# A change to a kernel

A Trainium2 kernel in Tile for eight cores. Each change is traced through the code before it is run; then its result is given, and at the end why.

## The inputs

From the reference program:

~~~python
kernel_name = 'mk_adj_preln_d2_adj_256_6af9d3'
~~~

The reference program's inputs, by name, type and shape, before any split over the cores:

~~~text
x: bfloat16 [128, 128, 256]
adj: bfloat16 [128, 128, 128]
L0_gnn_weight: bfloat16 [256, 256]
L0_gnn_bias: bfloat16 [256]
L1_gnn_fc_w: bfloat16 [256, 2048]
L1_gnn_fc_b: bfloat16 [2048]
L1_gnn_q_w: bfloat16 [256, 1]
L1_gnn_q_b: bfloat16 [1]
L1_gnn_k_w: bfloat16 [256, 1]
L1_gnn_k_b: bfloat16 [1]
L1_gnn_fp_w: bfloat16 [2048, 256]
L1_gnn_fp_b: bfloat16 [256]
~~~

## The kernel

This version passes the check below. Lines that stand in the diff are not repeated here, as marked.

~~~python
# ... lines 1 to 3 stand in the diff
from concourse import mybir
from concourse.masks import make_identity
ACT = mybir.ActivationFunctionType
OP = mybir.AluOpType
AX = mybir.AxisListType
F32 = mybir.dt.float32
BF = mybir.dt.bfloat16
# ... lines 11 to 16 stand in the diff
ALL8 = ("core_a", "core_b", "hbm")
def input_shard_spec():
    return {
        "x": (ALL8, None, None),
        "adj": (ALL8, None, None),
        "L1_gnn_fc_w": (None, ALL8),
        "L1_gnn_fc_b": (ALL8,),
        "L1_gnn_fp_w": (ALL8, None),
    }
def kernel(tc, ins, outs):
    nc = tc.nc
    x, adj, out = ins["x"], ins["adj"], outs[0]
    groups = [list(range(8))]
    MQ = D + 2
    MC = D + 4
    PS = bass.MemoryType.PSUM
    with (
        tc.tile_pool(name="const", bufs=1) as cp,
        tc.tile_pool(name="io", bufs=1) as io,
        tc.tile_pool(name="work", bufs=2) as wk,
# ... lines 37 to 48 stand in the diff
        w0 = cp.tile([P, 2, D], BF, name="w0")
# ... lines 50 to 73 stand in the diff
        maskh = cp.tile([P, H, P], BF, name="maskh")
        mg = cp.tile([P, GS], F32, name="mg")
        mh = cp.tile([P, H], F32, name="mh")
        b0h = cp.tile([P, D], BF, name="b0h")
        fks = [cp.tile([P, 2, P], BF, name=f"fk{i}") for i in range(2)]
        rsns = [cp.tile([P, P], BF, name=f"rsn{i}") for i in range(2)]
        nhalf = cp.tile([P, GS], F32, name="nhalf")
        nc.gpsimd.memset(nhalf[:], -0.5)
        for i in range(2):
            nc.gpsimd.memset(fks[i][:], 0.0)
            nc.gpsimd.memset(rsns[i][:], 0.0)
        def consts():
            nc.vector.reduce_sum(out=mg[:], in_=ident[:, 0:GS * H].rearrange("p (g h) -> p g h", h=H), axis=AX.X)
            nc.vector.reduce_sum(out=mh[:], in_=ident[:, 0:GS * H].rearrange("p (g h) -> p h g", h=H), axis=AX.X)
            nc.vector.tensor_copy(maskg[:], mg[:].unsqueeze(2).to_broadcast([P, GS, P]))
            nc.vector.tensor_copy(maskh[:], mh[:].unsqueeze(2).to_broadcast([P, H, P]))
        fct = cp.tile([P, 2, D], BF, name="fct")
        fcbb = cp.tile([P, 2, P], BF, name="fcbb")
        msg = cp.tile([P, 2, MC], BF, name="msg")
# ... lines 93 to 105 stand in the diff
                    nc.tensor.matmul(
                        pm[:, 0:MQ], fct[:, dc, s * P:(s + 1) * P], fpx[:, dc, :], start=dc == 0, stop=dc == 1)
                for dc in range(2):
                    nc.tensor.matmul(
                        pm[:, MQ:MQ + 1], fpx[:, dc, s * P:(s + 1) * P], fcb[:, dc:dc + 1],
                        start=dc == 0, stop=dc == 1)
                for dc in range(2):
                    nc.tensor.matmul(
# ... lines 114 to 119 stand in the diff
                    mall[:].rearrange("p r s c -> p r (s c)"), msg[:].rearrange("p s c -> p (s c)"),
                    remote_sem=recv, repeat="R p f -> S p R f")
                cc.wait_inc(recv, inc, acquire=[mall[:]])
        def bias_qk():
            nc.vector.tensor_tensor(
                out=bqk[:], in0=mall[:, :, :, MC - 1], in1=qkb[:].unsqueeze(1).to_broadcast([P, H, 2]), op=OP.add)
        def bias_row():
            cbc = cp.tile([P, 2], F32, name="cbc")
            nc.vector.reduce_sum(out=cbc[:], in_=mall[:, :, :, MQ].rearrange("p h c -> p c h"), axis=AX.X)
            nc.vector.tensor_tensor(out=cbc[:], in0=cbc[:], in1=fpbc[:], op=OP.add)
            cbb = cp.tile([P, 2, P], BF, name="cbb")
            nc.vector.tensor_copy(cbb[:], cbc[:].unsqueeze(2).to_broadcast([P, 2, P]))
            pcb = ps.tile([P, D], F32, name="pcb", tag="sm")
            for oc in range(2):
# ... lines 134 to 197 stand in the diff
                    nc.tensor.matmul(
                        pa[:, j, ic, :], s["r1"][:, 2 * pr + j, ic * P:(ic + 1) * P], s["adjt"][:, 2 * pr + j, :],
# ... lines 200 to 209 stand in the diff
                    nc.tensor.matmul(
# ... lines 211 to 221 stand in the diff
                out=s["r2"][:, g, :], in0=s["x1"][:, g, :], scalar1=s["mv2"][:, g, 0:1], scalar2=0.0,
# ... lines 223 to 335 stand in the diff
            for ic in range(2):
                nc.tensor.matmul(
                    pv[:], s["r2t"][:, g, ic, :], mall[:, 2 * hp:2 * hp + 2, ic, 0:D],
# ... lines 339 to 350 stand in the diff
            for h in range(H):
                nc.tensor.matmul(
# ... lines 353 to 358 stand in the diff
            t = st[G]["t", pr]
# ... lines 360 to 371 stand in the diff
                inc = cc.remote_dma_broadcast_einops(
                    ev[:].rearrange("p r g d -> p r (g d)"), s["o", pr][:].rearrange("p g d -> p (g d)"),
# ... lines 374 to 404 stand in the diff
            at(t + 0.7, b_exp, G)
# ... lines 406 to 426 stand in the diff
                    tt = t + 0.8 + step * g + 1.2
                    at(tt, c_t, G, g // 2)
                    at(tt + 0.6, c_tanh, G, g // 2)
# ... lines 430 to 448 stand in the diff
                stage_b(k + 1, t, 1.1)
                stage_v(k + 1, t + 1.8, 0.9)
# ... lines 451 to 459 stand in the diff
~~~

## The check

Each version is built for the chip and then run in the instruction-level simulator with its race detector on. The run must end, and the outputs must be finite and agree with the reference within bounds. A version can fail by a data race, a semaphore race, a deadlock, NaN or inf, wrong values, a read of memory that it has not written, or a refusal by the build. The simulator fills memory that was never written with NaN and refuses most reads of bytes that still belong to an earlier tile. Tile gives a tile its slot at its first write; tiles of one tag take their slots in the order in which the code first writes them, while other ready work may be reordered; a deadlock over slots is found when the kernel is built.

## Change 1, to the kernel above

~~~diff
--- before.py
+++ after.py
@@ -1,3 +1,4 @@
+import contextlib
 import numpy as np
 import concourse.bass as bass
 import concourse.tile as tile
@@ -11,6 +12,8 @@
 P = 128
 NG = 16
 GS = 4
+SIZES = [2, 4, 4, 4, 2]
+STARTS = [0, 2, 6, 10, 14]
 H = 8
 D = 256
 SHIFT = 39.6
@@ -37,12 +40,14 @@
         tc.tile_pool(name="dram", bufs=2, space=bass.MemoryType.DRAM) as dp,
         tc.tile_pool(name="ps", bufs=1, space=PS) as ps,
     ):
-        NW = NG // GS
+        NW = len(SIZES)
         xv = x.rearrange("g n d -> n g d")
         av = adj.rearrange("g n m -> n g m")
         ov = out.rearrange("(r g) n d -> n r g d", r=8)
-        xs = [io.tile([P, GS, D], BF, name=f"x{G}") for G in range(NW)]
-        ads = [io.tile([P, GS, P], BF, name=f"a{G}") for G in range(NW)]
+        xs = [io.tile([P, SIZES[G], D], BF, name=f"x{G}") for G in range(NW)]
+        ads = [io.tile([P, SIZES[G], P], BF, name=f"a{G}") for G in range(NW)]
+        def gsl(G):
+            return slice(STARTS[G], STARTS[G] + SIZES[G])
         fcw = cp.tile([P, 2, D], BF, name="fcw")
         fpx = cp.tile([P, 2, MQ], BF, name="fpx")
         fcb = cp.tile([P, 2], BF, name="fcb")
@@ -50,24 +55,24 @@
         b0 = cp.tile([P, D], BF, name="b0")
         fpbc = cp.tile([P, 2], BF, name="fpbc")
         qkb = cp.tile([P, 2], BF, name="qkb")
-        nc.sync.dma_start(out=ads[0][:], in_=av[:, 0:GS, :])
+        nc.sync.dma_start(out=ads[0][:], in_=av[:, gsl(0), :])
         nc.scalar.dma_start(out=fpx[:, :, D:D + 1], in_=ins["L1_gnn_q_w"].rearrange("(c p) d -> p c d", p=P))
-        nc.sync.dma_start(out=xs[0][:], in_=xv[:, 0:GS, :])
+        nc.sync.dma_start(out=xs[0][:], in_=xv[:, gsl(0), :])
         nc.scalar.dma_start(out=fpx[:, :, D + 1:D + 2], in_=ins["L1_gnn_k_w"].rearrange("(c p) d -> p c d", p=P))
         nc.sync.dma_start(out=fcw[:], in_=ins["L1_gnn_fc_w"].rearrange("(c p) d -> p c d", p=P))
         nc.scalar.dma_start(out=fcb[:], in_=ins["L1_gnn_fc_b"].rearrange("(c p) -> p c", p=P))
         nc.sync.dma_start(out=fpx[:, :, 0:D], in_=ins["L1_gnn_fp_w"].rearrange("(c p) d -> p c d", p=P))
         nc.sync.dma_start(out=w0[:], in_=ins["L0_gnn_weight"].rearrange("(c p) d -> p c d", p=P))
         nc.sync.dma_start(out=b0[:], in_=ins["L0_gnn_bias"][:].unsqueeze(0).to_broadcast([P, D]))
-        nc.sync.dma_start(out=xs[1][:], in_=xv[:, GS:2 * GS, :])
-        nc.sync.dma_start(out=ads[1][:], in_=av[:, GS:2 * GS, :])
+        nc.sync.dma_start(out=xs[1][:], in_=xv[:, gsl(1), :])
+        nc.sync.dma_start(out=ads[1][:], in_=av[:, gsl(1), :])
         nc.sync.dma_start(out=fpbc[:], in_=ins["L1_gnn_fp_b"].rearrange("(c p) -> p c", p=P))
         nc.sync.dma_start(out=qkb[:, 0:1], in_=ins["L1_gnn_q_b"][:].unsqueeze(0).to_broadcast([P, 1]))
         nc.sync.dma_start(out=qkb[:, 1:2], in_=ins["L1_gnn_k_b"][:].unsqueeze(0).to_broadcast([P, 1]))
         def loads_late():
             for G in range(2, NW):
-                nc.sync.dma_start(out=xs[G][:], in_=xv[:, G * GS:(G + 1) * GS, :])
-                nc.sync.dma_start(out=ads[G][:], in_=av[:, G * GS:(G + 1) * GS, :])
+                nc.sync.dma_start(out=xs[G][:], in_=xv[:, gsl(G), :])
+                nc.sync.dma_start(out=ads[G][:], in_=av[:, gsl(G), :])
         ident = cp.tile([P, P], BF, name="ident")
         make_identity(nc, ident[:])
         maskg = cp.tile([P, GS, P], BF, name="maskg")
@@ -93,13 +98,14 @@
         mall = cp.tile([P, 8, 2, MC], BF, name="mall")
         cb = cp.tile([P, D], F32, name="cb")
         bqk = cp.tile([P, H, 2], F32, name="bqk")
-        def fold():
-            ptw = ps.tile([P, 2, D], BF, name="ptw", tag="tp")
+        def fold_t():
+            ptw = ps.tile([P, 2, D], BF, name="ptw", tag="y", bufs=2)
             for dc in range(2):
                 for ic in range(2):
                     nc.tensor.transpose(ptw[:, dc, ic * P:(ic + 1) * P], fcw[:, ic, dc * P:(dc + 1) * P], ident[:])
             nc.scalar.activation(fct[:], ptw[:], ACT.Copy)
             nc.scalar.activation(fcbb[:], fcb[:].unsqueeze(2).to_broadcast([P, 2, P]), ACT.Copy)
+        def fold_m():
             for s in range(2):
                 pm = ps.tile([P, MC], F32, name="pm", tag="v", bufs=2)
                 for dc in range(2):
@@ -114,6 +120,7 @@
                         pm[:, MQ + 1:MC], fcbb[:, dc, :], fpx[:, dc, D + s:D + s + 1],
                         start=dc == 0, stop=dc == 1)
                 nc.scalar.activation(msg[:, s, :], pm[:], ACT.Copy)
+        def fold_send():
             with tc.collective(replica_groups=groups, shared_outs=[mall[:]], sems=1) as cc:
                 (recv,) = cc.sems
                 inc = cc.remote_dma_broadcast_einops(
@@ -134,64 +141,92 @@
                 nc.tensor.matmul(pcb[:, oc * P:(oc + 1) * P], cbb[:, oc, :], ident[:], start=True, stop=True)
             nc.vector.tensor_copy(cb[:], pcb[:])
         st = [dict() for _ in range(NW)]
+        def a_amax(G):
+            s = st[G]
+            amax = s["amax"] = wk.tile([P, SIZES[G]], F32, name="amax", bufs=3)
+            nc.vector.reduce_max(out=amax[:], in_=ads[G][:], axis=AX.X)
         def a_stats(G):
-            s = st[G]
-            xg, ag = xs[G], ads[G]
-            bn = wk.tile([P, GS, 6], F32, name="bn1")
-            mv = wk.tile([P, GS, 2], F32, name="mv1")
-            rs1 = s["rs1"] = wk.tile([P, GS], F32, name="rs1")
-            r1 = s["r1"] = wk.tile([P, GS, D], BF, name="r1")
-            amax = s["amax"] = wk.tile([P, GS], F32, name="amax", bufs=3)
-            nc.vector.reduce_max(out=amax[:], in_=ag[:], axis=AX.X)
-            for g in range(GS + 1):
-                if g < GS:
+            a_amax(G)
+            a_stats_x(G)
+            a_rs1(G)
+        def a_rs1(G):
+            s = st[G]
+            rs1 = s["rs1"] = wk.tile([P, SIZES[G]], F32, name="rs1")
+            nc.gpsimd.tensor_scalar(out=rs1[:], in0=s["mv"][:, :, 1], scalar1=1e-5, scalar2=None, op0=OP.add)
+            nc.gpsimd.tensor_tensor(out=rs1[:], in0=rs1[:], in1=nhalf[:, 0:SIZES[G]], op=OP.pow)
+        def a_stats_x(G):
+            s = st[G]
+            n = SIZES[G]
+            xg = xs[G]
+            bn = wk.tile([P, n, 6], F32, name="bn1")
+            mv = s["mv"] = wk.tile([P, n, 2], F32, name="mv1")
+            r1 = s["r1"] = wk.tile([P, n, D], BF, name="r1")
+            for g in range(n + 1):
+                if g < n:
                     nc.vector.bn_stats(bn[:, g, :], xg[:, g, :])
                 if g:
                     nc.vector.bn_aggr(mv[:, g - 1, :], bn[:, g - 1, :])
-            for g in range(GS):
+            for g in range(n):
                 nc.vector.tensor_scalar(
                     out=r1[:, g, :], in0=xg[:, g, :], scalar1=mv[:, g, 0:1], scalar2=0.0,
                     op0=OP.subtract, op1=OP.max)
-            nc.gpsimd.tensor_scalar(out=rs1[:], in0=mv[:, :, 1], scalar1=1e-5, scalar2=None, op0=OP.add)
-            nc.gpsimd.tensor_tensor(out=rs1[:], in0=rs1[:], in1=nhalf[:], op=OP.pow)
-        def a_prep(G):
-            s = st[G]
-            dd = wk.tile([P, GS, P], F32, name="dd", bufs=1)
+        def a_dd(G):
+            s = st[G]
+            n = SIZES[G]
+            s["dd"] = dd = wk.tile([P, n, P], F32, name="dd", bufs=1)
             nc.gpsimd.tensor_tensor(
-                out=dd[:], in0=ads[G][:], in1=s["amax"][:].unsqueeze(2).to_broadcast([P, GS, P]), op=OP.subtract)
-            is1 = s["is1"] = wk.tile([P, GS], F32, name="is1", bufs=3)
-            gt1 = s["gt1"] = wk.tile([P, GS], F32, name="gt1", bufs=3)
+                out=dd[:], in0=ads[G][:], in1=s["amax"][:].unsqueeze(2).to_broadcast([P, n, P]), op=OP.subtract)
+        def a_ab(G):
+            s = st[G]
+            ab = s["ab"] = wk.tile([P, SIZES[G], P], BF, name="ab")
+            nc.scalar.activation(ab[:], s["dd"][:], ACT.Exp, scale=1e7)
+        def a_xb(G):
+            s = st[G]
+            n = SIZES[G]
+            is1 = s["is1"] = wk.tile([P, n], F32, name="is1", bufs=3)
+            gt1 = s["gt1"] = wk.tile([P, n], F32, name="gt1", bufs=3)
             nc.gpsimd.tensor_scalar(out=is1[:], in0=s["amax"][:], scalar1=1.0, scalar2=None, op0=OP.is_equal)
             nc.gpsimd.tensor_scalar(
                 out=gt1[:], in0=s["amax"][:], scalar1=1.0, scalar2=float(np.exp(SHIFT)), op0=OP.is_gt, op1=OP.mult)
-            xb = s["xb"] = wk.tile([P, GS, D], BF, name="xb")
+            xb = s["xb"] = wk.tile([P, n, D], BF, name="xb")
             nc.gpsimd.tensor_tensor(
-                out=xb[:], in0=xs[G][:], in1=b0h[:].unsqueeze(1).to_broadcast([P, GS, D]), op=OP.add)
-            ab = s["ab"] = wk.tile([P, GS, P], BF, name="ab")
-            nc.scalar.activation(ab[:], dd[:], ACT.Exp, scale=1e7)
+                out=xb[:], in0=xs[G][:], in1=b0h[:].unsqueeze(1).to_broadcast([P, n, D]), op=OP.add)
+        def a_prep(G):
+            a_dd(G)
+            a_xb(G)
+            a_ab(G)
         def a_tr(G):
             s = st[G]
-            pt = s["pt"] = ps.tile([P, 2, GS, P], BF, name="pt", tag="tp")
-            for g in range(GS):
+            n = SIZES[G]
+            pt = s["pt"] = ps.tile([P, 2, n, P], BF, name="pt", tag="tp")
+            for g in range(n):
                 nc.tensor.transpose(pt[:, 0, g, :], ads[G][:, g, :], ident[:])
-            for g in range(GS):
+        def a_tr2(G):
+            s = st[G]
+            n = SIZES[G]
+            pt = s["pt"]
+            for g in range(n):
                 nc.tensor.transpose(pt[:, 1, g, :], s["ab"][:, g, :], ident[:])
-        def a_trev(G):
-            s = st[G]
-            adjt = s["adjt"] = wk.tile([P, GS, P], BF, name="adjt")
-            nc.vector.tensor_tensor(
-                out=adjt[:], in0=s["pt"][:, 0], in1=s["rs1"][:].unsqueeze(2).to_broadcast([P, GS, P]), op=OP.mult)
-            abt = s["abt"] = wk.tile([P, GS, P], BF, name="abt", bufs=3)
+        def a_abt(G):
+            s = st[G]
+            abt = s["abt"] = wk.tile([P, SIZES[G], P], BF, name="abt", bufs=3)
             nc.scalar.activation(abt[:], s["pt"][:, 1], ACT.Copy)
-            s["x1"] = wk.tile([P, GS, D], BF, name="x1", bufs=3)
-            s["r2"] = wk.tile([P, GS, D], BF, name="r2")
-            s["bn2"] = wk.tile([P, GS, 6], F32, name="bn2")
-            s["mv2"] = wk.tile([P, GS, 2], F32, name="mv2")
-            s["rs2"] = wk.tile([P, GS], F32, name="rs2", bufs=3)
-            s["r2t"] = wk.tile([P, GS, 2, P], BF, name="r2t")
-            s["hb"] = wk.tile([P, GS, D], F32, name="hb", bufs=3)
+        def a_adjt(G):
+            s = st[G]
+            n = SIZES[G]
+            adjt = s["adjt"] = wk.tile([P, n, P], BF, name="adjt")
+            nc.vector.tensor_tensor(
+                out=adjt[:], in0=s["pt"][:, 0], in1=s["rs1"][:].unsqueeze(2).to_broadcast([P, n, P]), op=OP.mult)
+            s["x1"] = wk.tile([P, n, D], BF, name="x1", bufs=3)
+            s["r2"] = wk.tile([P, n, D], BF, name="r2")
+            s["bn2"] = wk.tile([P, n, 6], F32, name="bn2")
+            s["mv2"] = wk.tile([P, n, 2], F32, name="mv2")
+            s["rs2"] = wk.tile([P, n], F32, name="rs2", bufs=3)
+            s["r2t"] = wk.tile([P, n, 2, P], BF, name="r2t")
+            s["hb"] = wk.tile([P, n, D], F32, name="hb", bufs=3)
         def a_pa(G, pr):
             s = st[G]
+            n = SIZES[G]
             pa = s["pa", pr] = ps.tile([P, 2, 2, P], F32, name="pa", tag="l0", bufs=2)
             for j in range(2):
                 for ic in range(2):
@@ -200,10 +235,12 @@
                         start=True, stop=True)
         def a_aht(G, pr):
             s = st[G]
+            n = SIZES[G]
             aht = s["aht", pr] = wk.tile([P, 2, 2, P], BF, name="aht")
             nc.scalar.activation(aht[:], s["pa", pr][:], ACT.Copy)
         def a_po(G, pr):
             s = st[G]
+            n = SIZES[G]
             po = s["po", pr] = ps.tile([P, 2, D], F32, name="po", tag="l0", bufs=2)
             for j in range(2):
                 for ic in range(2):
@@ -211,11 +248,13 @@
                         po[:, j, :], s["aht", pr][:, j, ic, :], w0[:, ic, :], start=ic == 0, stop=ic == 1)
         def a_x1(G, pr):
             s = st[G]
+            n = SIZES[G]
             nc.vector.tensor_tensor(
                 out=s["x1"][:, 2 * pr:2 * pr + 2, :], in0=s["po", pr][:], in1=s["xb"][:, 2 * pr:2 * pr + 2, :],
                 op=OP.add)
         def a_ln2(G, g):
             s = st[G]
+            n = SIZES[G]
             nc.vector.bn_stats(s["bn2"][:, g, :], s["x1"][:, g, :])
             nc.vector.bn_aggr(s["mv2"][:, g, :], s["bn2"][:, g, :])
             nc.vector.tensor_scalar(
@@ -223,113 +262,129 @@
                 op0=OP.subtract, op1=OP.max)
         def a_rs2(G):
             s = st[G]
+            n = SIZES[G]
             nc.gpsimd.tensor_scalar(out=s["rs2"][:], in0=s["mv2"][:, :, 1], scalar1=1e-5, scalar2=None, op0=OP.add)
-            nc.gpsimd.tensor_tensor(out=s["rs2"][:], in0=s["rs2"][:], in1=nhalf[:], op=OP.pow)
+            nc.gpsimd.tensor_tensor(out=s["rs2"][:], in0=s["rs2"][:], in1=nhalf[:, 0:n], op=OP.pow)
         def a_pr2(G, pr):
             s = st[G]
+            n = SIZES[G]
             pr2 = s["pr2", pr] = ps.tile([P, 2, 2, P], BF, name="pr2", tag="tp")
             for j in range(2):
                 for ic in range(2):
                     nc.tensor.transpose(pr2[:, j, ic, :], s["r2"][:, 2 * pr + j, ic * P:(ic + 1) * P], ident[:])
         def a_r2t(G, pr):
             s = st[G]
+            n = SIZES[G]
             nc.scalar.activation(s["r2t"][:, 2 * pr:2 * pr + 2], s["pr2", pr][:], ACT.Copy)
         def a_hb(G):
             s = st[G]
-            for g in range(GS):
+            n = SIZES[G]
+            for g in range(n):
                 nc.gpsimd.tensor_scalar(
                     out=s["hb"][:, g, :], in0=s["r2"][:, g, :], scalar1=s["rs2"][:, g:g + 1], scalar2=0.0,
                     op0=OP.mult, op1=OP.add)
             nc.gpsimd.tensor_tensor(
-                out=s["hb"][:], in0=s["hb"][:], in1=cb[:].unsqueeze(1).to_broadcast([P, GS, D]), op=OP.add)
+                out=s["hb"][:], in0=s["hb"][:], in1=cb[:].unsqueeze(1).to_broadcast([P, n, D]), op=OP.add)
         def b_pq(G):
             s = st[G]
-            pq = s["pq"] = ps.tile([P, GS, H, 2], F32, name="pq", tag="sm")
-            for g in range(GS):
+            n = SIZES[G]
+            pq = s["pq"] = ps.tile([P, n, H, 2], F32, name="pq", tag="sm")
+            for g in range(n):
                 for ic in range(2):
                     nc.tensor.matmul(
                         pq[:, g], s["r2t"][:, g, ic, :], mall[:, :, ic, D:MQ], start=ic == 0, stop=ic == 1)
         def b_kq(G):
             s = st[G]
-            kq = s["kq"] = wk.tile([P, GS, H, 2], F32, name="kq")
+            n = SIZES[G]
+            kq = s["kq"] = wk.tile([P, n, H, 2], F32, name="kq")
             nc.vector.tensor_tensor(
                 out=kq[:].rearrange("p g h t -> p g (h t)"), in0=s["pq"][:].rearrange("p g h t -> p g (h t)"),
-                in1=s["rs2"][:].unsqueeze(2).to_broadcast([P, GS, 2 * H]), op=OP.mult)
+                in1=s["rs2"][:].unsqueeze(2).to_broadcast([P, n, 2 * H]), op=OP.mult)
             nc.vector.tensor_tensor(
                 out=kq[:].rearrange("p g h t -> p g (h t)"), in0=kq[:].rearrange("p g h t -> p g (h t)"),
-                in1=bqk[:].rearrange("p h t -> p (h t)").unsqueeze(1).to_broadcast([P, GS, 2 * H]), op=OP.add)
+                in1=bqk[:].rearrange("p h t -> p (h t)").unsqueeze(1).to_broadcast([P, n, 2 * H]), op=OP.add)
         def b_exp(G):
             s = st[G]
+            n = SIZES[G]
             fk, kq = fks[G % 2], s["kq"]
-            e01 = s["e01"] = wk.tile([P, GS, H], F32, name="e01")
-            eq = s["eq"] = wk.tile([P, GS, H], F32, name="eq")
+            e01 = s["e01"] = wk.tile([P, n, H], F32, name="e01")
+            eq = s["eq"] = wk.tile([P, n, H], F32, name="eq")
             nc.scalar.activation(e01[:], kq[:, :, :, 1], ACT.Exp, scale=0.01)
             nc.scalar.activation(eq[:], kq[:, :, :, 0], ACT.Exp, scale=0.99)
             nc.scalar.activation(
-                fk[:, 0, 0:GS * H].rearrange("p (g h) -> p g h", h=H), kq[:, :, :, 1], ACT.Exp, scale=0.99)
+                fk[:, 0, 0:n * H].rearrange("p (g h) -> p g h", h=H), kq[:, :, :, 1], ACT.Exp, scale=0.99)
         def b_fk(G):
             s = st[G]
+            n = SIZES[G]
             fk, eq = fks[G % 2], s["eq"]
-            gsc = s["gsc"] = wk.tile([P, GS, H], F32, name="gsc")
-            nc.vector.tensor_tensor(
-                out=gsc[:], in0=s["e01"][:], in1=s["rs2"][:].unsqueeze(2).to_broadcast([P, GS, H]), op=OP.mult)
-            nc.vector.tensor_tensor(
-                out=eq[:], in0=eq[:], in1=s["is1"][:].unsqueeze(2).to_broadcast([P, GS, H]), op=OP.mult)
-            nc.vector.tensor_tensor(
-                out=fk[:, 1, 0:GS * H].rearrange("p (g h) -> p g h", h=H), in0=eq[:],
-                in1=s["gt1"][:].unsqueeze(2).to_broadcast([P, GS, H]), op=OP.add)
-            e01b = s["e01b"] = wk.tile([P, GS, H], BF, name="e01b")
+            gsc = s["gsc"] = wk.tile([P, n, H], F32, name="gsc")
+            nc.vector.tensor_tensor(
+                out=gsc[:], in0=s["e01"][:], in1=s["rs2"][:].unsqueeze(2).to_broadcast([P, n, H]), op=OP.mult)
+            nc.vector.tensor_tensor(
+                out=eq[:], in0=eq[:], in1=s["is1"][:].unsqueeze(2).to_broadcast([P, n, H]), op=OP.mult)
+            nc.vector.tensor_tensor(
+                out=fk[:, 1, 0:n * H].rearrange("p (g h) -> p g h", h=H), in0=eq[:],
+                in1=s["gt1"][:].unsqueeze(2).to_broadcast([P, n, H]), op=OP.add)
+            e01b = s["e01b"] = wk.tile([P, n, H], BF, name="e01b")
             nc.gpsimd.tensor_copy(e01b[:], s["e01"][:])
         def b_pf(G):
             s = st[G]
+            n = SIZES[G]
             pf = s["pf"] = ps.tile([P, 2, P], BF, name="pf", tag="tp")
             for j in range(2):
                 nc.tensor.transpose(pf[:, j, :], fks[G % 2][:, j, :], ident[:])
         def b_lr(G):
             s = st[G]
-            lk = s["lk"] = wk.tile([P, GS, P], BF, name="lk")
-            nc.vector.tensor_tensor(
-                out=lk[:], in0=maskg[:], in1=s["pf"][:, 0:1, :].to_broadcast([P, GS, P]), op=OP.mult)
+            n = SIZES[G]
+            lk = s["lk"] = wk.tile([P, n, P], BF, name="lk")
+            nc.vector.tensor_tensor(
+                out=lk[:], in0=maskg[:, 0:n, :], in1=s["pf"][:, 0:1, :].to_broadcast([P, n, P]), op=OP.mult)
             rf = s["rf"] = wk.tile([P, H, P], BF, name="rf")
             nc.vector.tensor_tensor(
                 out=rf[:], in0=maskh[:], in1=s["pf"][:, 1:2, :].to_broadcast([P, H, P]), op=OP.mult)
-            s["en"] = wk.tile([P, GS, H, P], BF, name="en")
-            s["psm"] = ps.tile([P, GS, H], F32, name="psm", tag="sm")
+            s["en"] = wk.tile([P, n, H, P], BF, name="en")
+            s["psm"] = ps.tile([P, n, H], F32, name="psm", tag="sm")
         def b_py(G, g, hh):
             s = st[G]
+            n = SIZES[G]
             py = s["py", g, hh] = ps.tile([P, 4, P], F32, name="py", tag="y", bufs=2)
             nc.tensor.matmul(py[:], s["lk"][:, g, :], s["rf"][:, 4 * hh:4 * hh + 4, :], start=True, stop=True)
         def b_en(G, g, hh):
             s = st[G]
+            n = SIZES[G]
             nc.vector.scalar_tensor_tensor(
                 out=s["en"][:, g, 4 * hh:4 * hh + 4, :], in0=s["py", g, hh][:], scalar=1.0,
                 in1=s["abt"][:, g:g + 1, :].to_broadcast([P, 4, P]), op0=OP.max, op1=OP.mult)
         def b_sum(G, g):
             s = st[G]
+            n = SIZES[G]
             for h in range(H):
                 nc.tensor.matmul(
                     s["psm"][:, g, h:h + 1], s["en"][:, g, h, :], s["e01b"][:, g, h:h + 1], start=True, stop=True)
         def b_rs(G):
             s = st[G]
+            n = SIZES[G]
             rsn = rsns[G % 2]
             with nc.allow_low_precision(reason="softmax reciprocal feeds a bf16 matmul operand"):
-                nc.vector.reciprocal(rsn[:, 0:GS * H], s["psm"][:].rearrange("p g h -> p (g h)"))
+                nc.vector.reciprocal(rsn[:, 0:n * H], s["psm"][:].rearrange("p g h -> p (g h)"))
             pn = ps.tile([P, P], BF, name="pn", tag="sm")
             nc.tensor.transpose(pn[:], rsn[:], ident[:])
-            rst = wk.tile([GS * H, P], BF, name="rst")
-            nc.vector.tensor_copy(rst[:], pn[0:GS * H, :])
-            rd = dp.tile([GS * H, P], BF, name="rd")
+            rst = wk.tile([n * H, P], BF, name="rst")
+            nc.vector.tensor_copy(rst[:], pn[0:n * H, :])
+            rd = dp.tile([n * H, P], BF, name="rd")
             nc.sync.dma_start(out=rd[:], in_=rst[:])
-            rsb = s["rsb"] = wk.tile([P, GS, H * P], BF, name="rsb", bufs=1)
+            rsb = s["rsb"] = wk.tile([P, n, H * P], BF, name="rsb", bufs=1)
             nc.sync.dma_start(
                 out=rsb[:].rearrange("p g f -> p (g f)"),
-                in_=rd[:].rearrange("a b -> (a b)").unsqueeze(0).to_broadcast([P, GS * H * P]))
+                in_=rd[:].rearrange("a b -> (a b)").unsqueeze(0).to_broadcast([P, n * H * P]))
         def b_norm(G, g):
             s = st[G]
+            n = SIZES[G]
             e = s["en"][:, g].rearrange("p h n -> p (h n)")
             nc.vector.tensor_tensor(out=e, in0=e, in1=s["rsb"][:, g], op=OP.mult)
         def v_mm(G, g, hp):
             s = st[G]
+            n = SIZES[G]
             if hp == 0:
                 s["v", g] = wk.tile([P, H, D], BF, name="v", bufs=8)
             pv = s["pv", g, hp] = ps.tile([P, 2, D], F32, name="pv", tag="v", bufs=2)
@@ -339,12 +394,14 @@
                     start=ic == 0, stop=ic == 1)
         def v_ev(G, g, hp):
             s = st[G]
+            n = SIZES[G]
             for k in range(2):
                 h = 2 * hp + k
                 nc.scalar.activation(
                     s["v", g][:, h, :], s["pv", g, hp][:, k, :], ACT.Copy, scale=s["gsc"][:, g, h:h + 1])
         def c_av(G, g):
             s = st[G]
+            n = SIZES[G]
             pr, j = divmod(g, 2)
             if j == 0:
                 s["pav", pr] = ps.tile([P, 2, D], F32, name="pav", tag="l0", bufs=2)
@@ -353,6 +410,7 @@
                     s["pav", pr][:, j, :], s["en"][:, g, h, :], s["v", g][:, h, :], start=h == 0, stop=h == H - 1)
         def c_t(G, pr):
             s = st[G]
+            n = SIZES[G]
             t = s["t", pr] = wk.tile([P, 2, D], F32, name="t")
             nc.vector.tensor_tensor(out=t[:], in0=s["pav", pr][:], in1=s["hb"][:, 2 * pr:2 * pr + 2, :], op=OP.add)
         def c_tanh(G, pr):
@@ -360,12 +418,14 @@
             nc.scalar.activation(t[:], t[:], ACT.Tanh, scale=0.5)
         def c_o(G, pr):
             s = st[G]
+            n = SIZES[G]
             o = s["o", pr] = wk.tile([P, 2, D], BF, name="o", bufs=3)
             nc.vector.scalar_tensor_tensor(
                 out=o[:], in0=s["t", pr][:], scalar=0.5, in1=s["x1"][:, 2 * pr:2 * pr + 2, :],
                 op0=OP.mult, op1=OP.add)
         def c_send(G, pr):
             s = st[G]
+            n = SIZES[G]
             ev = s["ev", pr] = io.tile([P, 8, 2, D], BF, name="ev", bufs=4)
             with tc.collective(replica_groups=groups, shared_outs=[ev[:]], sems=1) as cc:
                 (recv,) = cc.sems
@@ -374,31 +434,30 @@
                     remote_sem=recv, repeat="R p f -> S p R f")
                 cc.wait_inc(recv, inc, acquire=[ev[:]])
         def c_out(G, pr):
-            idx = G * 2 + pr
+            idx = STARTS[G] + 2 * pr
             for j in range(2):
-                nc.sync.dma_start(out=ov[:, :, 2 * idx + j, :], in_=st[G]["ev", pr][:, :, j, :])
+                nc.sync.dma_start(out=ov[:, :, idx + j, :], in_=st[G]["ev", pr][:, :, j, :])
         events = []
         def at(t, fn, *a):
             events.append((t, len(events), fn, a))
         def stage_a(G, t):
+            np_ = SIZES[G] // 2
             at(t, a_tr, G)
-            at(t + 0.6, a_trev, G)
-            at(t + 1.5, a_pa, G, 0)
-            at(t + 1.8, a_aht, G, 0)
-            at(t + 2.0, a_pa, G, 1)
-            at(t + 2.5, a_aht, G, 1)
-            at(t + 2.9, a_po, G, 0)
-            at(t + 3.4, a_x1, G, 0)
-            at(t + 3.6, a_po, G, 1)
-            at(t + 4.1, a_x1, G, 1)
-            for g in range(GS):
-                at(t + 4.2 + 0.6 * g, a_ln2, G, g)
-            at(t + 5.6, a_pr2, G, 0)
-            at(t + 6.0, a_r2t, G, 0)
-            at(t + 6.6, a_rs2, G)
-            at(t + 7.0, a_pr2, G, 1)
-            at(t + 7.4, a_r2t, G, 1)
-            at(t + 7.6, a_hb, G)
+            at(t, a_tr2, G)
+            at(t + 0.6, a_adjt, G)
+            at(t + 0.6, a_abt, G)
+            for p in range(np_):
+                at(t + 1.5 + 0.5 * p, a_pa, G, p)
+                at(t + 1.8 + 0.7 * p, a_aht, G, p)
+                at(t + 2.9 + 0.7 * p, a_po, G, p)
+                at(t + 3.4 + 0.7 * p, a_x1, G, p)
+            for g in range(SIZES[G]):
+                at(t + 3.5 + 0.6 * g + 0.2 * np_, a_ln2, G, g)
+            for p in range(np_):
+                at(t + 4.6 + 1.4 * p, a_pr2, G, p)
+                at(t + 5.0 + 1.4 * p, a_r2t, G, p)
+            at(t + 4.2 + 1.2 * np_, a_rs2, G)
+            at(t + 5.2 + 1.2 * np_, a_hb, G)
         def stage_b(G, t, step):
             at(t, b_pq, G)
             at(t + 0.3, b_kq, G)
@@ -406,21 +465,21 @@
             at(t + 1.2, b_fk, G)
             at(t + 1.7, b_pf, G)
             at(t + 2.0, b_lr, G)
-            for i in range(8):
+            for i in range(2 * SIZES[G]):
                 g, hh = divmod(i, 2)
                 tt = t + 2.6 + step * i
                 at(tt, b_py, G, g, hh)
                 at(tt + 0.3, b_en, G, g, hh)
                 if hh:
                     at(tt + 1.3, b_sum, G, g)
-            at(t + 2.6 + step * 7 + 1.4, b_rs, G)
+            at(t + 2.6 + step * (2 * SIZES[G] - 1) + 1.4, b_rs, G)
         def stage_v(G, t, step):
-            for u in range(16):
+            for u in range(4 * SIZES[G]):
                 g, hp = divmod(u, 4)
                 at(t + step * u, v_mm, G, g, hp)
                 at(t + step * u + 0.5, v_ev, G, g, hp)
         def stage_c(G, t, step):
-            for g in range(GS):
+            for g in range(SIZES[G]):
                 at(t + 0.6 * g, b_norm, G, g)
                 at(t + 0.8 + step * g, c_av, G, g)
                 if g % 2:
@@ -430,19 +489,55 @@
                     at(tt + 1.2, c_o, G, g // 2)
                     at(tt + 1.5, c_send, G, g // 2)
                     at(tt + 7.0, c_out, G, g // 2)
-        at(2.9, fold)
-        at(3.0, consts)
-        at(3.2, lambda: nc.vector.tensor_scalar(
-            out=b0h[:], in0=b0[:], scalar1=0.5, scalar2=None, op0=OP.add))
-        at(3.7, a_stats, 0)
-        at(4.0, a_prep, 0)
-        stage_a(0, 7.0)
-        at(10.0, loads_late)
-        at(8.5, a_stats, 1)
-        at(8.6, a_prep, 1)
-        at(12.5, bias_qk)
-        at(14.0, bias_row)
-        T = [15.0, 30.0, 49.0, 68.0, 84.0]
+        def run():
+            for _, _, fn, a in sorted(events, key=lambda e: e[:2]):
+                fn(*a)
+            events.clear()
+        def mk_b0h():
+            nc.vector.tensor_scalar(out=b0h[:], in0=b0[:], scalar1=0.5, scalar2=None, op0=OP.add)
+        with tc.manual_schedule():
+            a_amax(0)
+            a_dd(0)
+            a_tr(0)
+            fold_t()
+            a_ab(0)
+            fold_m()
+            fold_send()
+            a_stats_x(0)
+            a_rs1(0)
+            a_tr2(0)
+            consts()
+            mk_b0h()
+            a_xb(0)
+            a_abt(0)
+            a_adjt(0)
+            a_pa(0, 0)
+            a_aht(0, 0)
+            a_po(0, 0)
+            a_amax(1)
+            a_dd(1)
+            a_ab(1)
+            a_stats_x(1)
+            a_rs1(1)
+            a_x1(0, 0)
+            a_ln2(0, 0)
+            a_ln2(0, 1)
+            a_rs2(0)
+            a_pr2(0, 0)
+            a_r2t(0, 0)
+            a_xb(1)
+            loads_late()
+            bias_qk()
+            bias_row()
+            a_hb(0)
+        last = {}
+        T = [0.0]
+        for k in range(-1, NW):
+            w = 0.5
+            for stage, cost in ((k, 1.2), (k + 1, 2.9), (k + 2, 0.6)):
+                if 0 <= stage < NW:
+                    w += cost * SIZES[stage]
+            T.append(T[-1] + w)
         for k in range(-1, NW):
             t = T[k + 1]
             if k + 1 < NW:
@@ -451,9 +546,11 @@
             if k >= 0:
                 stage_c(k, t + 0.5, 2.0)
             if k + 2 < NW:
-                stage_a(k + 2, t + 5.0)
+                stage_a(k + 2, t + (5.0 if k >= 0 else 2.0))
             if k + 3 < NW:
-                at(t + 13.0, a_stats, k + 3)
-                at(t + 14.5, a_prep, k + 3)
-        for _, _, fn, a in sorted(events, key=lambda e: e[:2]):
-            fn(*a)
+                at(T[k + 2] - 6.0, a_stats, k + 3)
+                at(T[k + 2] - 4.5, a_prep, k + 3)
+        with contextlib.ExitStack() as es:
+            for ins_ in last.values():
+                es.enter_context(tc.issue_after(ins_))
+            run()
~~~

### Trace

1. Hunks in order.
- Header: `import contextlib`, `SIZES = [2, 4, 4, 4, 2]`, `STARTS = [0, 2, 6, 10, 14]`.
- Loads: `NW` becomes 5; `xs`/`ads` are sized per wave; `gsl(G)` slices DRAM.
- Fold: split into `fold_t`, `fold_m`, `fold_send`; `ptw` moves from PSUM tag "tp" to "y".
- Stage A: stats, prep, transposes and evacuations split; `s["mv"]` and `s["dd"]` are new names; shapes use n.
- Stages B, V, C: `GS` becomes n; `maskg`, `fks`, `rsns` are sliced; `rst`/`rd`/`rsb` take n.
- `c_out`: index from `STARTS`.
- Stage timings: loops over pairs.
- Driver: a `tc.manual_schedule()` prologue, computed `T`, an empty `last`.

2. Sizes and DRAM indices. 2+4+4+4+2 = 16, and the slices are 0:2, 2:6, 6:10, 10:14, 14:16, so each graph is loaded once. `xs` and `ads` total the same 16 graphs, so SBUF hardly grows. Output: wave 0 gives idx 0; wave 1 gives 2 and 4; wave 4 gives 14; with `idx + j` the rows are 0..15, each once. Eight `ev` tiles are made (1+2+2+2+1), as many as 4 waves times 2. No index leaves its tensor.

3. PSUM space. Tags are tp 1, y 2, v 2, l0 2, sm 1: 8 banks. `ptw` is 2*256*2 = 1024 bytes in a 2048-byte `y` slot; `pt` at n=4 is 2*4*128*2 = 2048 bytes. All fit one bank each.

4. Half-written `pt`. `a_tr(0)` writes `pt[:, 0]`, then `ptw` is transposed elsewhere, then `a_tr2(0)` writes `pt[:, 1]`. Could the later transposes spoil the first half? The Trainium skill's PSUM page says that a transpose clears bits over the bank, not data, and overwrites only its own output. Pairs are aligned in 128-wide rows. Both readers, `a_adjt(0)` and `a_abt(0)`, come after `a_tr2(0)`, so no partial read meets a write. Both halves survive.

5. Names before reads in the prologue.
- `a_dd(0)` reads `s["amax"]` from `a_amax(0)` and sets `s["dd"]`; `a_ab(0)` reads it.
- `a_stats_x(0)` sets `s["mv"]` and fills both columns by `bn_aggr`: at n=2 the loop runs g=0,1,2, aggregating at 1 and 2. `a_rs1` reads `mv[:, :, 1]` afterwards.
- `mk_b0h()` precedes `a_xb(0)`, which writes `is1`, `gt1`, `xb`.
- `a_adjt(0)` registers `x1`, `r2`, `hb` before `a_x1`, `a_ln2`, `a_hb`.
- `bias_row()` precedes `a_hb(0)`, which reads `cb`.
- `fold_send()` precedes `bias_qk()`, which reads `mall`.
No missing key or unwritten operand.

6. Does the fixed prologue order deadlock over slots? `dd` has bufs=1: `dd(0)` is read by `a_ab(0)` before `a_dd(1)`. "tp" holds `pt(0)` until `a_abt(0)` and `a_adjt(0)`, then `a_pr2(0, 0)` takes it. "l0" gets `pa` and `po`, two slots. `r1`, `mv1`, `rs1`, `xb`, `ab` each get a second tile, within 2. "y" holds only `ptw`; "v" holds two `pm`; "sm" holds `pcb`. Every producer is written above its consumer on all engines, and by the counts above each tile finds a free slot or is first written below the last reader of the tile that holds it, so no cycle forms. The collective follows `fold_m` on each core and its data depend on nothing below it. The body of `manual_schedule` is not printed; nothing here points to a conflict with it.

7. `T` by hand: widths 8.7, 16.9, 19.3, 18.1, 11.1, 2.9 give T = 0, 8.7, 25.6, 44.9, 63.0, 74.1, 77.0. The largest index used is `T[5]`; `T[k + 2]` is used only for k ≤ 1.

8. First wave of events. `stage_b(0, 0)`: pq 0, kq 0.3, exp 0.7, fk 1.2, pf 1.7, lr 2.0, py from 2.6, `b_rs` 2.6+3.3+1.4 = 7.3, after the last `b_sum` at 7.2. `stage_a(1, 2.0)`: tr and tr2 2.0, adjt/abt 2.6, pa 3.5 and 4.0, po 4.9 and 5.6, x1 5.4 and 6.1, ln2 5.9, 6.5, 7.1, 7.7, pr2 6.6 and 8.0, r2t 7.0 and 8.4, rs2 8.6, hb 9.6. Each pr2 follows the ln2 pair it needs. Does `a_tr(1)` take "tp" from `pf(0)` before its reader? Both stand at 2.0, but `b_lr` has the lower sequence number, so it is emitted first. `b_pq(1)` at 8.7 follows r2t at 8.4, and `b_kq(1)` at 9.0 follows rs2 at 8.6. Order holds.

9. Short waves elsewhere. For n=2, offsets from t: x1 3.4, ln2 3.9 and 4.5, pr2 4.6, r2t 5.0, rs2 5.4, hb 6.4 (time is `t + 5.2 + 1.2 * np_`; np_ is 1). Wave 4 starts A at 49.9 and hb at 56.3, before `stage_b(4)` at 63.0. Its stats at 38.9 and prep at 40.4 come first. Step 8's pattern holds at the end.

10. Rotating tiles. `r2t(2)` is first written at 18.7; `v_mm(0)` ended at 8.1. `r2t(3)` at 35.6; `v_mm(1)` ended at 24.0. `x1(3)` at 34.0 replaces `x1(0)`, last read by `c_o(0, 0)` at 14.4. `is1(3)` replaces `is1(0)`, read at 1.2. `rsb` (bufs=1): wave 1 at 20.4 after `b_norm(0)` at 9.8; wave 2 at 37.3 after `b_norm(1)` at 27.9. `v` (8 slots): wave 2's third graph reuses wave 0's first, consumed at 10.0. "l0" around 31..34: `pav(1, 1)` holds one slot from 30.9 to 34.1 while pa and po pass through the other, each read before the next write (32.4, 33.1, 34.0). "sm": `pq`, `psm`, `pn` alternate as each is read. No later first write has to precede the read that frees its slot.

11. Stale columns. For wave 4, `fks[0]` keeps wave 2's columns 16:32. `b_pf` transposes all columns. `rf` then has nonzero rows 16..31, but `lk` uses `maskg[:, 0:n, :]`, zero there for g=0,1. The products are finite times 0. Wave 0 finds memset zeros. `rsn` holds old finite reciprocals in 16:32, and only `pn[0:n * H, :]` is copied. Nothing leaks into the result.

12. DRAM bounce and operands. `rst` [16, 128] goes to `rd` and is read back as 16*128 = 2048 values per partition, which is `rsb`'s 2*1024. `nhalf[:, 0:n]` matches `rs2`. GpSimd operands (`dd`, `xb`, `mv`, `amax`) are all SBUF; PSUM is read by VectorE and ScalarE only.

13. Driver residue. `last` is empty, so the `ExitStack` enters nothing and `run()` emits all events. `loads_late()` now precedes every event, including `a_stats(2)` at 2.7.

14. Weighing. No fault was found. The riskiest access is wave 4's read of `fks[0]` with old columns, closed by `in0=maskg[:, 0:n, :]`; next is the fixed prologue with single-slot `dd` and "tp", closed by the order of its lines. What remains open is the unprinted handling of the collective inside the manual block. The forecast is a pass.

Verdict before the run: it passes the check (chance of passing: 80 in 100).

### Result

The version passed the check.

## Why change 1 passed

A near version deadlocked:

~~~text
concourse.bass_interp.DeadlockException: Deadlock detected!
Tile ptw_174 (needed by I-175, InstMatmult from kernel.py::105) is waiting for a slot of tag 'tp' of pool 'ps' (bufs=1); all of that tag's slots are held by pt_171.
If the tiles on a line above must be live at the same time, raise bufs= for their tag or give some of them another tag.
Core 0, ins I-176, InstMatmult from kernel.py::105 deadlocked waiting for instruction I-175, InstMatmult from kernel.py::105 to start in instruction I-176
Core 0, ins I-177, InstMatmult from kernel.py::105 deadlocked waiting for instruction I-175, InstMatmult from kernel.py::105 to start in instruction I-177
[cut]
~~~

From that version to this one:

~~~diff
--- before.py
+++ after.py
@@ -100,5 +100,5 @@
         bqk = cp.tile([P, H, 2], F32, name="bqk")
         def fold_t():
-            ptw = ps.tile([P, 2, D], BF, name="ptw", tag="tp")
+            ptw = ps.tile([P, 2, D], BF, name="ptw", tag="y", bufs=2)
             for dc in range(2):
                 for ic in range(2):
~~~

The easiest break was PSUM tag "tp", one slot in pool `ps` (`bufs=1`). In the prologue `a_tr(0)` first writes `pt[:, 0]`, which takes that slot. The slot is free only once `a_abt(0)` and `a_adjt(0)` have read `pt`. `a_abt(0)` needs `pt[:, 1]` from `a_tr2(0)`, which is written after `fold_t()`.

The near version kept `ptw` on "tp". Its message names that pair: `ptw_174` waits for a slot of 'tp', all held by `pt_171`. The transposes of `ptw` come before `a_tr2(0)` on TensorE. The `fct` copy that reads `ptw` also comes before `a_ab(0)` on ScalarE, and `a_tr2(0)` needs `ab`. So the release of `pt` stands behind the tile that waits for it. That the block keeps the written order is likely: `manual_schedule` is not printed, but this result fits it.

The passing line, `tag="y", bufs=2`, gives `ptw` its own slot, and no `py` is live yet. The rule that a tile takes its slot at its first write and keeps it until its readers finish comes from the Tile rules and the message.

The earlier kernel also put `ptw` on "tp". There `at(2.9, fold)` ran its transposes and copy before `stage_a(0, 7.0)` wrote `pt`.

The trace in hindsight. Step 6 decided it: "tp" holds `pt(0)` until its two readers, and "y" holds only `ptw` in the prologue. It closed the real risk without saying that the move off "tp" was what the order needed; step 14 ranked old `fks` columns above it.

Step 9 is false: "ln2 3.9 and 4.5". With `3.5 + 0.6 * g + 0.2 * np_` and `np_` 1, the offsets are 3.7 and 4.3; both still precede pr2 at 4.6.

Step 6 rested on the unprinted `manual_schedule`. The pass settles step 14's open doubt, the collective inside that block, for the simulator only; no run on a chip is shown.

To carry over. When a prologue under `manual_schedule` splits the writes of a tile in a one-slot tag and puts other work between them, check that no tile of the same tag is first written before the split tile's last reader can run.
